# A change to a kernel

A Trainium2 kernel in raw Bass. Each change is traced through the code before it is run; then its result is given, and at the end why.

## The inputs

From the reference program:

~~~python
kernel_name = 'mk_conv_seq_d4_conv_nchw128_r2_38d5db'
~~~

The reference program's inputs, by name, type and shape:

~~~text
x: float32 [32, 64, 56, 56]
L0_conv_w1: float32 [64, 64, 3, 3]
L0_conv_gamma1: float32 [64]
L0_conv_beta1: float32 [64]
L0_conv_w2: float32 [64, 64, 3, 3]
L0_conv_gamma2: float32 [64]
L0_conv_beta2: float32 [64]
L1_conv_ln_g: float32 [64]
L1_conv_ln_b: float32 [64]
L1_conv_in_proj_w: float32 [64, 16]
L1_conv_conv_w: float32 [32, 4]
L1_conv_conv_b: float32 [32]
L1_conv_x_proj_w: float32 [33, 32]
L1_conv_dt_proj_w: float32 [32, 1]
L1_conv_dt_proj_b: float32 [32]
L1_conv_A_log: float32 [32, 16]
L1_conv_D: float32 [32]
L1_conv_out_proj_w: float32 [16, 32]
L2_conv_W1: float32 [32, 4, 64]
L2_conv_b1: float32 [32, 4]
L2_conv_W2: float32 [32, 4, 4, 3, 3]
L2_conv_b2: float32 [32, 4]
L2_conv_W3: float32 [32, 64, 4]
L2_conv_b3: float32 [32, 64]
L3_conv_k_td: float32 [9, 64, 64]
L3_conv_k_dt: float32 [9, 64, 64]
L3_conv_k_lr: float32 [9, 64, 64]
L3_conv_k_rl: float32 [9, 64, 64]
~~~

## The kernel

This version passes the check below. Parts that the changes do not touch are left out, as marked.

~~~python
from contextlib import ExitStack
import concourse.bass as bass
from concourse import mybir
ALU = mybir.AluOpType
ACT = mybir.ActivationFunctionType
F32 = mybir.dt.float32
BF16 = mybir.dt.bfloat16
F32R = mybir.dt.float32r
P = 128
C = 64
HC = 4
GR = 4
DI = 32
NS = 16
H = W = 56
HW = H * W
HALF = W // 2
PIX = H * HALF
KW = 9
KS = 5
PADS = 2
EPS = 1e-5
PE_AT = {1: ["last3"], 2: ["bc0"], 3: ["bc1"], 5: ["project", "lnc"], 7: ["sum0", "lnv", "tap0"], 8: ["tap1"],
         9: ["tap2", "tap3"], 10: ["z"], 11: ["sum1", "dt"], 14: ["sum2"]}
ACT_AT = {5: ["bc0"], 6: ["bc1"], 7: ["relu"], 8: ["cast0"], 9: ["lnc"], 10: ["evacuate"], 11: ["lnv", "cast1"],
          13: ["shift"], 14: ["silu", "u", "z", "exp"], 15: ["dt"]}
DVE_AT = {2: ["min"], 3: ["add_x", "gate"], 6: ["rest0"], 8: ["rest1"], 9: ["scale"]}
POOL_AT = {0: ["delta_log"], 2: ["delta_u"]}
SP_AT = {5: ["copy"], 7: ["part0"], 9: ["part1"], 10: ["part2"], 11: ["store"]}
LEAD = {"du": 3, "decay": 4, "drive": 1}
TASKS = [{"tap0": "u"}.get(n, n) for j in range(16) for n in PE_AT.get(j, ())
         if n[:2] in ("bc", "ln", "z", "dt") or n == "tap0"]
SLOTS = 8
PACK_A = [("conv1", 6 * P), ("conv2", 6 * P), ("halves", P), ("vecs", 5)]
PACK_C = [("conv_in", 2 * P), ("gate_in", 2 * P), ("taps", 4 * P), ("spread_bc", 2 * P), ("select_d", 4 * P),
          ("reduce_n", 4 * DI), ("skip", P), ("proj_out", C), ("residual", 2 * C),
          ("centre", P), ("average", P), ("dt_rows", 2 * P), ("vecs", 6), ("a_log", 16)]
PACK_D = [("w1b1", C + 1), ("w2", 9 * P), ("w3", C), ("ident", C), ("b3", C), ("ones", 1), ("b2", 1)]
PACK_S = [("scan", 4 * KS * P)]
def columns(pack):
    at, out = 0, {}
    for name, n in pack:
        out[name] = (at, at + n)
        at += n
    return out, at
def build(nc, x, pack_a, pack_c, pack_d, pack_s, out):
    N = x.shape[0]
    PAIRS = N // 2
    QT = 4
    QR = HALF // QT
    QN = QR * W
    T = 448
    TR = T // W
    KT = HW // T
    ST = 2 * KT
    UN = 4 * GR
    GRP = N // 2
    CH = GRP // 2
# ... lines 59 to 63 left out
    y1 = nc.dram_tensor("y1_pairs", (N, P, PIX), F32, kind="Internal").ap()
    y2 = nc.dram_tensor("y2_nchw", (N, C, H, W), F32, kind="Internal").ap()
    copies = nc.dram_tensor("delta_copy", (2, P, T), F32, kind="Internal").ap()
    x3 = nc.dram_tensor("x3_column_pairs", (N, P, H, HALF + 1), F32, kind="Internal").ap()
    with ExitStack() as ctx:
        def sem(name):
            return ctx.enter_context(nc.semaphore(name))
        def sb(stack, name, shape, dt=F32):
            return stack.enter_context(nc.sbuf_tensor(name, shape, dt))
        ps = ctx.enter_context(nc.psum_tensor("ps", [P, 8, 512], F32))
# ... lines 74 to 108 left out
            dlt = sb(m, "dlt", [P, 2, T])
# ... lines 110 to 118 left out
        with ExitStack() as m:
# ... lines 120 to 126 left out
            R = sb(m, "R", [P, GRP, PIX])
# ... lines 128 to 130 left out
        def barrier(e, k):
            e.drain().then_inc(phase_done, 1)
            e.wait_ge(phase_done, 5 * k)
        def conv_sems(s):
            return {n: sem(f"{s}_{n}") for n in (
                "weights_ready", "in_loaded0", "in_loaded1", "padded", "high", "split",
                "conv_done", "psum_free",
                "stored0", "stored1", "out_ready", "stat_chain", "stat_mean", "stat_halves",
                "stat_var", "stat_rstd")}
        sa, sbm = conv_sems("a"), conv_sems("b")
        pads_zeroed = sem("pads_zeroed")
        S = {n: sem("c_" + n) for n in (
# ... lines 143 to 149 left out
        spread_in = [sem(f"c_spread_in{i}") for i in range(SLOTS)]
        D = {n: sem("d_" + n) for n in (
            "loaded0", "loaded1", "zeroed", "gates", "prep_mm", "prep_v", "bias_ready", "conv_done", "evacuated",
            "mm0", "mm1", "row0", "row1", "copied0", "copied1", "stored0", "stored1")}
        def vec_a(i):
            return wa[:, ca["vecs"][0] + i:ca["vecs"][0] + i + 1]
        def vec_c(i):
            return wc[:, cc["vecs"][0] + i:cc["vecs"][0] + i + 1]
        def wcs(name, i, n):
            a = cc[name][0] + i * n
            return wc[:, a:a + n]
        SCALE1, SHIFT1, SCALE2, SHIFT2 = 10, 11, 12, 13
        def col(i, n=1):
            return bn[:, i:i + n]
        def conv_pe(pe, s, layer):
            pe.wait_ge(s["weights_ready"], 1)
            with pe.Fori(0, PAIRS) as i:
                for b in range(2):
                    pe.wait_ge(s["split"], i * 2 + (b + 1))
                    for q in range(QT):
                        pe.wait_ge(s["psum_free"], i * 8 + b * QT + q + 1)
# ... lines 171 to 177 left out
        def split_high(v, s, n, b, ready, count):
            v.wait_ge(ready, count)
            if not isinstance(n, int) or n:
                v.wait_ge(s["conv_done"], n * 4)
            v.tensor_copy(xparts[:, b, 0, :, :], xpad[:, b, :, :]).then_inc(s["high"], 1)
        def split_low(v, s, n, b):
            v.wait_ge(s["high"], n + 1)
            v.tensor_tensor(xparts[:, b, 1, :, :], xpad[:, b, :, :], xparts[:, b, 0, :, :].bitcast(F32), ALU.subtract)\
                .then_inc(s["split"], 1)
        def conv_dve(v, s, ready, i, b, last=False):
            n = i * 2 + b
            for q in range(QT):
                if q == 0 and not last:
                    split_high(v, s, n + 1, 1 - b, *ready(i + b, 1 - b))
                if q == 2 and not last:
                    split_low(v, s, n + 1, 1 - b)
                v.wait_ge(s["conv_done"], n * 4 + (q + 5))
                if q == 0:
                    v.wait_ge(s[f"stored{b}"], i * s["store_steps"] + 16)
                v.tensor_copy(yout[:, b, q * QN:(q + 1) * QN], ps[:, b * QT + q, 0:QN]).then_inc(s["out_ready"], 1)
                v.bn_stats(stats[:, i * 8 + (b * QT + q), :], ps[:, b * QT + q, 0:QN]).then_inc(s["psum_free"], 1)
        def convs_dve(v, s, ready):
            split_high(v, s, 0, 0, *ready(0, 0))
            split_low(v, s, 0, 0)
            with v.Fori(0, PAIRS - 1) as i:
                for b in range(2):
                    conv_dve(v, s, ready, i, b)
            conv_dve(v, s, ready, PAIRS - 1, 0)
            conv_dve(v, s, ready, PAIRS - 1, 1, last=True)
        def batch_stats(v, s, g0, scale, shift):
            n = [0]
            def step(ins):
                n[0] += 1
                ins.then_inc(s["stat_chain"], 1)
                v.wait_ge(s["stat_chain"], n[0])
            v.wait_ge(s["psum_free"], 8 * PAIRS + 8)
            step(v.bn_aggr(col(0, 2), stats[:, :, :]))
            step(v.tensor_copy(col(2), col(0)))
            v.scalar_tensor_tensor(col(3), col(0), col(0), col(1), ALU.mult, ALU.add).then_inc(s["stat_mean"], 1)
            v.wait_ge(s["stat_halves"], 1)
            step(v.tensor_copy(col(4, 2), ps[:, 0, 0:2]))
            step(v.tensor_scalar(col(6), col(4), -1.0, None, ALU.mult))
            v.scalar_tensor_tensor(col(7), col(4), col(6), col(5), ALU.mult, ALU.add).then_inc(s["stat_var"], 1)
            v.wait_ge(s["stat_rstd"], 2)
            step(v.tensor_scalar(col(7), col(7), EPS, -0.5, ALU.add, ALU.mult))
# ... lines 223 to 227 left out
        def rstd_act(a, s):
            a.wait_ge(s["stat_var"], 1)
            a.activation(col(14), col(7), ACT.Ln, bias=vec_a(4)).then_inc(s["stat_rstd"], 1)
            a.wait_ge(s["stat_rstd"], 1)
            a.activation(col(8), col(14), ACT.Exp, scale=-0.5).then_inc(s["stat_rstd"], 1)
        def halves_pe(pe, s):
            pe.wait_ge(s["stat_mean"], 1)
            pe.matmul(ps[:, 0, 0:2], wa[:, ca["halves"][0]:ca["halves"][1]], col(2, 2),
                      start=True, stop=True).then_inc(s["stat_halves"], 1)
        sa["store_steps"], sbm["store_steps"] = 16, 32
        UB = [0, 1, 2, 0, 1, 2, 0, 1, 2, 3, 0, 1, 2, 3]
        assert len(UB) == ST
        BC = ["bc0", "bc1"]
        AHEAD = [(n, k) for k in range(6) for n in ("lnc", "lnv")] + [(n, 0) for n in ["u", "z", "dt"] + BC] + \
            [(n, 1) for n in ("u", "z", "dt")]
        BASE = len(AHEAD)
        AT = {}
        for t in range(ST):
            for name in TASKS:
                if not name.startswith("ln") or t == 0 or t >= 8:
                    AT[(t, name)] = len(AT)
        TMP = len(AT)
        assert TMP % 2 == 0
        DU_BANK, TMP_BANK, Y_BANK, O_BANK = 0, 5, 7, 7
        class Step:
            def __init__(self, p, t):
                self.p, self.t, self.ahead = p, t, False
                self.tile = p * ST + t
                self.next = p * ST + (t + 1)
                self.next_u = UB[(t + 1) % ST]
                self.par = (t + 1) % 2
                ft = (t + 2) % ST
                self.far = p * ST + (t + 2)
                self.far_s, self.far_k, self.far_u = ft // KT, ft % KT, UB[ft]
                self.far_xn = (p + (t + 2) // ST) * KT + ft % KT + 1
                self.has_ln = t == 0 or t >= 8
                self.ln = p * KT + 6 if t == 0 else p * KT + (KT + t - 8)
                self.ln_k = 6 if t == 0 else t - 8
                self.ln_pair = p if t == 0 else (p + 1) % PAIRS
                self.ln_out = p * ST if t == 0 else p * ST + t
            def tmp(self, name):
                i = AT[(self.t, name)]
                return self.p * TMP + (i + BASE), (i + BASE) % 2
            def two_back(self, name):
                order = [n for n in TASKS if not n.startswith("ln") or self.has_ln]
                i = order.index(name) - 2
                if i < 0:
                    return order[i], self.next - 1 if order[i].startswith("bc") else self.far - 1
                back = order[i]
                return back, self.next if back.startswith("bc") else self.ln if back.startswith("ln") else self.far
        class Ahead:
            def __init__(self, k):
                self.k, self.ahead = k, True
                self.par, self.next, self.next_u = 0, 0, 0
                self.far, self.far_s, self.far_k, self.far_u, self.far_xn = k, 0, k, UB[k], k + 1
                self.ln, self.ln_k, self.ln_pair, self.ln_out = k, k, 0, 0
            def tmp(self, name):
                i = AHEAD.index((name, self.k))
                return i, i % 2
            def two_back(self, name):
                i = AHEAD.index((name, self.k)) - 2
                return AHEAD[i] if i >= 0 else None
        def wait_bank(pe, st, name):
            back = st.two_back(name)
            if back is None:
                return
            back, n = back
            if back.startswith("bc"):
                pe.wait_ge(S["bc_ready"], n * 2 + int(back[2:]) + 1)
            elif back.startswith("ln"):
                pe.wait_ge(S["squared" if back == "lnc" else "var_copied"], n + 1)
            elif back == "z":
                pe.wait_ge(S["sz_ready"], n + 2)
            else:
                pe.wait_ge(S[{"u": "u_ready", "dt": "d_relu"}[back]], n + 1)
        def tmp_pe(pe, st, name, emit):
            n, bank = st.tmp(name)
            wait_bank(pe, st, name)
            emit(ps[:, TMP_BANK + bank, 0:T]).then_inc(S["tmp_done"], 1)
        def conv_tap(pe, st, k):
            n, bank = st.tmp("u")
            if k == 0:
                wait_bank(pe, st, "u")
                pe.wait_ge(S["xn_ready"], st.far_xn)
            a = st.far_k * T + k
            mm = pe.matmul(ps[:, TMP_BANK + bank, 0:T], wtap[:, st.far_s, k, :], xn[:, a:a + T],
                           start=(k == 0), stop=(k == 3))
            if k == 3:
                mm.then_inc(S["tmp_done"], 1)
        def pe_task(pe, st, name):
            if name == "z":
                def emit(o):
                    a = st.far_k * T + 3
                    return pe.matmul(o, wcs("gate_in", st.far_s, P), xn[:, a:a + T], start=True, stop=True)
            elif name == "dt":
                pe.wait_ge(S["u_ready"], st.far + 1)
                def emit(o):
                    return pe.matmul(o, wdt[:, :], u[:, st.far_u, :], start=True, stop=True)
            elif name.startswith("bc"):
                def emit(o):
                    return pe.matmul(o, wcs("spread_bc", int(name[2:]), P), u[:, st.next_u, :], start=True, stop=True)
            elif name == "lnc":
                pe.wait_ge(S["x_relu"], st.ln + 1)
                def emit(o):
                    return pe.matmul(o, wcs("centre", 0, P), xres[:, :], start=True, stop=True)
            else:
                pe.wait_ge(S["squared"], st.ln + 1)
                def emit(o):
                    return pe.matmul(o, wcs("average", 0, P), xsq[:, :], start=True, stop=True)
            tmp_pe(pe, st, name, emit)
        def act_task(a, st, name):
            n, bank = st.tmp(name)
            src = ps[:, TMP_BANK + bank, 0:T]
            a.wait_ge(S["tmp_done"], n + 1)
            if name == "u":
                if not st.ahead:
                    a.wait_ge(S["y_gated"], st.tile + 2)
                a.activation(u[:, st.far_u, :], src, ACT.Silu, bias=vec_c(2)).then_inc(S["u_ready"], 1)
            elif name == "z":
                a.activation(sz[:, st.far_u, :], src, ACT.Silu).then_inc(S["sz_ready"], 1)
            elif name == "dt":
                if not st.ahead or st.k:
                    a.wait_ge(S["delta"], st.far)
                a.activation(dabs[:, :], src, ACT.Abs, bias=vec_c(3)).then_inc(S["d_abs"], 1)
                a.activation(drelu[:, :], src, ACT.Relu, bias=vec_c(3)).then_inc(S["d_relu"], 1)
                a.wait_ge(S["d_abs"], st.far + 1)
                a.activation(dexp[:, :], dabs[:, :], ACT.Exp, scale=-1.0).then_inc(S["d_exp"], 1)
                a.wait_ge(S["d_exp"], st.far + 1)
                a.activation(dln[:, :], dexp[:, :], ACT.Ln, bias=1.0).then_inc(S["d_ln"], 1)
                a.activation(dw[:, :], dexp[:, :], ACT.Identity, bias=1.0).then_inc(S["d_w"], 1)
                a.wait_ge(S["d_w"], st.far + 1)
                a.activation(dq[:, :], dw[:, :], ACT.Identity, bias=vec_c(4)).then_inc(S["d_q"], 1)
            elif name.startswith("bc"):
                if not st.ahead:
                    a.wait_ge(S["prod_done"], st.tile * UN + UN)
                a.copy(bsp[:, st.par, int(name[2:]), :], src).then_inc(S["bc_ready"], 1)
            elif name == "lnc":
                if not (st.ahead and st.k == 0):
                    a.wait_ge(S["scaled"], st.ln)
                a.copy(xcen[:, :], src).then_inc(S["centred"], 1)
                a.activation(xsq[:, :], src, ACT.Square).then_inc(S["squared"], 1)
            else:
                a.activation(xvar[:, :], src, ACT.Ln, bias=vec_c(5)).then_inc(S["var_copied"], 1)
                a.wait_ge(S["var_copied"], st.ln + 1)
                a.activation(xrstd[:, :], xvar[:, :], ACT.Exp, scale=-0.5).then_inc(S["rstd"], 1)
        def ln_load(sp, st):
            if not (st.ahead and st.k == 0):
                sp.wait_ge(S["x_summed"], st.ln)
            a = st.ln_k * T
            for dst, src in ((lnx, x), (lny, y2)):
                v = src.rearrange("(g n) c h w -> g (n c) (h w)", n=2)
                sp.dma_start(dst[:, :], v[st.ln_pair, :, a:a + T]).then_inc(S["ln_loaded"], 16)
        def ln_sum(v, st):
            v.wait_ge(S["ln_loaded"], (st.ln + 1) * 32)
            if not (st.ahead and st.k == 0):
                v.wait_ge(S["x_relu"], st.ln)
            v.scalar_tensor_tensor(xsum[:, :], lny[:, :], col(SCALE2), lnx[:, :], ALU.mult, ALU.add)\
                .then_inc(S["x_summed"], 1)
        def ln_relu(a, st):
            a.wait_ge(S["x_summed"], st.ln + 1)
            if not (st.ahead and st.k == 0):
                a.wait_ge(S["centred"], st.ln)
            a.activation(xres[:, :], xsum[:, :], ACT.Relu, bias=col(SHIFT2)).then_inc(S["x_relu"], 1)
        def ln_scale(v, st):
            v.wait_ge(S["rstd"], st.ln + 1)
            if not (st.ahead and st.k == 0):
                v.wait_ge(S["xn_ready"], st.ln)
            v.scalar_tensor_tensor(xg[:, :], xcen[:, :], vec_c(0), xrstd[:, :], ALU.mult, ALU.mult)\
                .then_inc(S["scaled"], 1)
        def ln_shift(a, st):
            a.wait_ge(S["scaled"], st.ln + 1)
            if not st.ahead:
                a.wait_ge(S["out_mm"], st.ln_out + 2)
            k = st.ln_k * T + 3
            a.activation(xn[:, k:k + T], xg[:, :], ACT.Identity, bias=vec_c(1)).then_inc(S["xn_ready"], 1)
        def delta_log(g, st):
            if not st.ahead:
                g.wait_ge(S["delta"], st.next)
            g.wait_ge(S["d_q"], st.next + 1)
            g.tensor_tensor(ds2[:, :], dexp[:, :], dq[:, :], ALU.subtract).then_inc(S["d_s2"], 1)
            g.wait_ge(S["d_s2"], st.next + 1)
            g.tensor_tensor(ds1[:, :], dln[:, :], ds2[:, :], ALU.add).then_inc(S["d_s1"], 1)
        def delta_min(v, st):
            v.wait_ge(S["d_s1"], st.next + 1)
            v.tensor_tensor(ds1[:, :], ds1[:, :], dexp[:, :], ALU.min).then_inc(S["d_min"], 1)
        def delta_times_u(g, st):
            if not st.ahead:
                g.wait_ge(S["dlt_stored"], st.next * 16)
                g.wait_ge(S["split"], st.next)
            g.wait_ge(S["d_min"], st.next + 1)
            g.tensor_tensor(dlt[:, 0, :], ds1[:, :], drelu[:, :], ALU.add).then_inc(S["delta"], 1)
            g.wait_ge(S["delta"], st.next + 1)
            g.wait_ge(S["u_ready"], st.next + 1)
            g.tensor_tensor(dlt[:, 1, :], dlt[:, 0, :], u[:, st.next_u, :], ALU.mult).then_inc(S["delta_u"], 1)
        def cast_part(a, st, part):
            if part == 0:
                a.wait_ge(S["delta_u"], st.next + 1)
                if not st.ahead:
                    a.wait_ge(S["stacked"], st.next * 192)
                src = dlt[:, 1, :]
            else:
                a.wait_ge(S["rest"], st.next + 1)
                src = rest[:, :]
            a.copy(parts[:, part, :], src).then_inc(S["cast"], 1)
        def rest_of(v, st, part):
            v.wait_ge(S["cast"], st.next * 2 + part + 1)
            if part == 0:
                v.tensor_tensor(rest[:, :], dlt[:, 1, :], parts[:, 0, :], ALU.subtract).then_inc(S["rest"], 1)
            else:
                v.tensor_tensor(parts[:, 2, :], rest[:, :], parts[:, 1, :], ALU.subtract).then_inc(S["split"], 1)
        def stack_part(sp, st, part):
            if not st.ahead and part == 0:
                sp.wait_ge(S["du_spread"], (st.next - 1) * UN + 1)
                sp.sem_inc(S["gates"], 1)
            if part < 2:
                sp.wait_ge(S["cast"], st.next * 2 + (part + 1))
            else:
                sp.wait_ge(S["split"], st.next + 1)
            for grp in range(GR):
                sp.dma_start(stack[DI * part:DI * (part + 1), st.par, grp, :],
                             parts[DI * grp:DI * (grp + 1), part, :]).then_inc(S["stacked"], 16)
        def copy_delta(sp, st):
            sp.wait_ge(S["delta"], st.next + 1)
            sp.dma_start(copies[st.par], dlt[:, 0, :]).then_inc(S["dlt_stored"], 16)
        def load_spread(sp, st, j):
            b, grp = j // GR, j % GR
            if j == 0:
                sp.wait_ge(S["dlt_stored"], st.tile * 16 + 16)
                sp.sem_inc(S["gates"], 1)
            sp.wait_ge(S["scan_done"], st.tile * UN + j + 1)
            lo = DI * grp + 8 * b
            src = copies[st.t % 2, lo:lo + 8].partition_broadcast(NS)
            sp.dma_start(da[:, j % SLOTS, :], src).then_inc(spread_in[j % SLOTS], 16)
        def unit(st, j):
            return (st, j) if j < UN else (Step(st.p, st.t + 1) if st.t + 1 < ST else Step(st.p + 1, 0), j - UN)
        def spread_du(pe, st, j):
            b, grp = j // GR, j % GR
            if j == 0:
                pe.wait_ge(S["stacked"], (st.tile + 1) * 192)
            pe.wait_ge(S["scan_done"], st.tile * UN + j + 5)
            pe.matmul(ps[:, DU_BANK + j % 4, 0:T], seld[0:96, b, :], stack[:, st.t % 2, grp, :],
                      start=True, stop=True).then_inc(S["du_spread"], 1)
        def decay(a, st, j):
            a.wait_ge(spread_in[j % SLOTS], st.tile * (UN // SLOTS * 16) + (j // SLOTS + 1) * 16)
            a.activation(da[:, j % SLOTS, :], da[:, j % SLOTS, :], ACT.Exp, scale=nega[:, j:j + 1])\
                .then_inc(S["exp_done"], 1)
        def drive(v, st, j):
            n = st.tile * UN + j
            v.wait_ge(S["du_spread"], n + 2)
            if j == 0:
                v.wait_ge(S["bc_ready"], st.tile * 2 + 1)
            du = ps[:, DU_BANK + j % 4, 0:T]
            v.tensor_tensor(du, du, bsp[:, st.t % 2, 0, :], ALU.mult).then_inc(S["dbu_done"], 1)
        def scan(v, st, j):
            n = st.tile * UN + j
            v.wait_ge(S["exp_done"], n + 3)
            v.wait_ge(S["dbu_done"], n + 3)
            v.wait_ge(S["prod_done"], n + 1)
            first = st.t % KT == 0
            v.tensor_tensor_scan(hs[:, j, :], da[:, j % SLOTS, :], ps[:, DU_BANK + j % 4, 0:T],
                                 0.0 if first else hs[:, j, T - 1:T], ALU.mult, ALU.add)\
                .then_inc(S["scan_done"], 1)
        def times_c(g, st, j):
            n = st.tile * UN + j
            g.wait_ge(S["scan_done"], n + 9)
            if j == 0:
                g.wait_ge(S["bc_ready"], st.tile * 2 + 2)
            if j % GR == 0:
                g.wait_ge(S["y_summed"], st.tile * 4 + j // GR + 3)
            g.tensor_tensor(prod[:, j % 8, :], hs[:, j, :], bsp[:, st.t % 2, 1, :], ALU.mult)\
                .then_inc(S["prod_done"], 1)
        def sum_states(pe, tile, b, ub=None):
            if b == 0:
                pe.wait_ge(S["y_gated"], tile + 2)
                pe.wait_ge(S["out_evac"], tile * 2 + 3)
                pe.matmul(ps[:, Y_BANK, 0:T], wcs("skip", 0, P), u[:, ub, :], start=True, stop=False)
            for grp in range(GR):
                pe.wait_ge(S["prod_done"], tile * UN + b * GR + grp + 17)
                mm = pe.matmul(ps[DI * grp:DI * (grp + 1), Y_BANK, 0:T], wcs("reduce_n", b, DI),
                               prod[:, (b * GR + grp) % 8, :], start=False, stop=(b == 3))
            mm.then_inc(S["y_summed"], 1)
        def gate(v, tile, ub):
            v.wait_ge(S["y_summed"], tile * 4 + 8)
            v.wait_ge(S["out_mm"], tile + 2)
            v.wait_ge(S["sz_ready"], tile + 2)
            v.tensor_tensor(yg[:, :], ps[:, Y_BANK, 0:T], sz[:, ub, :], ALU.mult).then_inc(S["y_gated"], 1)
        def project_out(pe, tile, s, k):
            pe.wait_ge(S["y_gated"], tile + 3)
            pe.wait_ge(S["out_evac"], tile * 2 + 3)
            for odd, lo in ((1, 0), (0, C)):
                o = ps[lo:lo + C, O_BANK, 0:T // 2]
                pe.matmul(o, wcs("proj_out", 0, C), yg[:, odd:T:2], start=True, stop=False)
                mm = pe.matmul(o, wcs("residual", s, C), xn[:, 3 + k * T + odd:3 + k * T + T:2], start=False, stop=True)
            mm.then_inc(S["out_mm"], 1)
        def evacuate(a, tile, par, n_before):
            a.wait_ge(S["out_mm"], tile + 3)
            a.wait_ge(S[f"out_stored{par}"], n_before * 16 + 16)
            for half, slot in ((0, 1), (1, 0)):
                src = ps[C * half:C * half + C, O_BANK, 0:T // 2].rearrange("p (r j) -> p r j", j=HALF)
                a.copy(otile[C * half:C * half + C, par, :, slot:slot + HALF], src).then_inc(S["out_evac"], 1)
        def store(sp, tile, par, img, k):
            sp.wait_ge(S["out_evac"], tile * 2 + 5)
            sp.dma_start(x3[img, :, k * TR:(k + 1) * TR, :], otile[:, par, :, :]).then_inc(S[f"out_stored{par}"], 16)
        def ended(p, t):
            tile = p * ST + (t - 1)
            tt = (t - 1) % ST
            par = tt % 2
            before = p * KT + (t // 2 if par else (t - 1) // 2)
            img = (p * 2 + (N - 1)) % N if t == 0 else p * 2 + tt // KT
            return tile, UB[tt], tt // KT, tt % KT, par, before, img
        COPIES = 1 + 55 + 28 + 1 + 110
        def steps_of(direction):
            return {0: (1, 55), 1: (56, 110), 2: (112, 166), 3: (167, 221)}[direction]
# ... lines 541 to 557 left out
        def position(d, m):
            return {0: m, 1: 110 - m, 2: m - 111, 3: 221 - m}[d] if isinstance(m, int) else \
                (m if d == 0 else 110 - m if d == 1 else m - 111 if d == 2 else 221 - m)
        def mms_before(d, m):
            return m - 1 if d < 2 else m - 2
        block = ctx.enter_context(nc.Block())
        @block.sync
        def _(sp):
            sp.dma_start(wa[:, :], pack_a).then_inc(pack_in, 16)
            sp.wait_ge(pads_zeroed, 1)
            def load_x(i, b):
                im = i * 2 + b
                rows = x[im].rearrange("c (r two) w -> c r two w", two=2)
                sp.dma_start(xpad[0:C, b, 1:HALF + 1, 1:W + 1], rows[:, :, 1, :]).then_inc(sa[f"in_loaded{b}"], 16)
                sp.dma_start(xpad[C:P, b, 0:HALF, 1:W + 1], rows[:, :, 0, :]).then_inc(sa[f"in_loaded{b}"], 16)
            load_x(0, 0)
            load_x(0, 1)
            with sp.Fori(0, PAIRS - 1) as i:
                for b in range(2):
                    sp.wait_ge(sa["split"], i * 2 + (b + 1))
                    load_x(i + 1, b)
            barrier(sp, 1)
            sp.dma_start(yin[:, 0, :], y1[0]).then_inc(sbm["in_loaded0"], 16)
            sp.dma_start(yin[:, 1, :], y1[1]).then_inc(sbm["in_loaded1"], 16)
            with sp.Fori(0, PAIRS - 1) as i:
                for b in range(2):
                    sp.wait_ge(sbm["padded"], i * 4 + (b + 1) * 2)
                    sp.dma_start(yin[:, b, :], y1[i * 2 + (2 + b)]).then_inc(sbm[f"in_loaded{b}"], 16)
            barrier(sp, 2)
            sp.dma_start(wc[:, :], pack_c).then_inc(pack_in, 16)
            for k in range(6):
                ln_load(sp, Ahead(k))
            st = Ahead(0)
            copy_delta(sp, st)
            for j in range(SLOTS):
                load_spread(sp, Step(0, 0), j)
            for part in range(3):
                stack_part(sp, st, part)
            with sp.Fori(0, PAIRS) as p:
                for t in range(ST):
                    st = Step(p, t)
                    tile, ub, s, k, par, before, img = ended(p, t)
                    if st.has_ln:
                        ln_load(sp, st)
                    for j in range(UN):
                        load_spread(sp, *unit(st, j + SLOTS))
                        for name in SP_AT.get(j, ()):
                            if name == "copy":
                                copy_delta(sp, st)
                            elif name == "store":
                                store(sp, tile, par, img, k)
                            else:
                                stack_part(sp, st, int(name[4:]))
            tile, ub, s, k, par, before, img = ended(PAIRS, 0)
            store(sp, tile, par, N - 1, k)
            sp.wait_ge(S["out_stored1"], (before + 2) * 16)
            sp.wait_ge(S["out_stored0"], (before + 1) * 16)
            barrier(sp, 3)
            sp.dma_start(wd[:, :], pack_d).then_inc(pack_in, 16)
            sp.dma_start(ws[:, :], pack_s).then_inc(pack_in, 16)
            sp.wait_ge(D["zeroed"], 1)
            with sp.Fori(0, N // 2) as i:
                for b in range(2):
                    sp.wait_ge(D["conv_done"], i * 8 + b * QT + 4)
                    sp.dma_start(xpad3[:, b, 1:H + 1, :], x3[i * 2 + b]).then_inc(D[f"loaded{b}"], 16)
        @block.tensor
        def _(pe):
            conv_pe(pe, sa, 0)
# ... lines 626 to 631 left out
            pe.matmul(ps[:, 0, 0:P], wcs("dt_rows", 0, P)[0:HC, :], wcs("dt_rows", 1, P)[0:HC, :],
                      start=True, stop=True).then_inc(S["wdt_mm"], 1)
            pe.wait_ge(S["ready"], 4)
            for k in range(6):
                st = Ahead(k)
                pe_task(pe, st, "lnc")
                pe_task(pe, st, "lnv")
            st = Ahead(0)
            for k in range(4):
                conv_tap(pe, st, k)
            for name in ["z", "dt"] + BC:
                pe_task(pe, st, name)
            st = Ahead(1)
            for k in range(4):
                conv_tap(pe, st, k)
            pe_task(pe, st, "z")
            pe_task(pe, st, "dt")
            for b in range(3):
                sum_states(pe, -1, b, UB[-1])
            for j in range(LEAD["du"]):
                spread_du(pe, Step(0, 0), j)
            with pe.Fori(0, PAIRS) as p:
                for t in range(ST):
                    st = Step(p, t)
                    tile, ub, s, k, par, before, img = ended(p, t)
                    for j in range(UN):
                        spread_du(pe, *unit(st, j + LEAD["du"]))
                        for name in PE_AT.get(j, ()):
                            if name == "project":
                                project_out(pe, tile, s, k)
                            elif name == "last3":
                                sum_states(pe, tile, 3)
                            elif name.startswith("sum"):
                                sum_states(pe, st.tile, int(name[3:]), UB[t])
                            elif name.startswith("tap"):
# ... lines 667 to 697 left out
                pe.sem_inc(D["gates"], 1)
# ... lines 699 to 709 left out
                def body(d, m, mi, half):
                    for ch in range(2):
                        if mi == 1:
                            pe.wait_ge(D[f"copied{ch}"], g * COPIES + 1)
                        else:
                            pe.wait_ge(D[f"row{ch}"], g * 220 + mms_before(d, m) + 1)
                        for s in range(KS):
                            w0 = (d * KS + s) * P
                            mm = pe.matmul(ps[:, 2 * ch + mi % 2, 0:CH * HALF], ws[:, w0:w0 + P],
                                           pv[:, ch, (mi - 1) % 4, :, s:s + HALF], start=(s == 0), stop=(s == KS - 1))
                        mm.then_inc(D[f"mm{ch}"], 1)
                def columns_start():
                    for ch in range(2):
                        pe.wait_ge(D[f"copied{ch}"], g * COPIES + 85)
                    pe.sem_inc(D["gates"], 1)
                scan_loops(pe, body, columns_start)
        @block.scalar
        def _(a):
# ... lines 728 to 732 left out
            def store_y1(i, b):
                a.wait_ge(sa["out_ready"], i * 8 + (b + 1) * QT)
                a.dma_start(y1[i * 2 + b], yout[:, b, :]).then_inc(sa[f"stored{b}"], 16)
# ... lines 736 to 738 left out
            for b in range(2):
                a.wait_ge(sa[f"stored{b}"], 16 * PAIRS + 16)
            rstd_act(a, sa)
            barrier(a, 1)
            def norm(i, b, first):
                a.wait_ge(sbm[f"in_loaded{b}"], (i + 1) * 16)
                if not first:
                    a.wait_ge(sbm["split"], i * 2 + (b - 1))
                for half, slot in ((0, 1), (1, 0)):
                    o = slice(C * half, C * half + C)
                    a.activation(xpad[o, b, slot:slot + HALF, 1:W + 1],
                                 yin[o, b, :].rearrange("p (r w) -> p r w", w=W), ACT.Relu,
                                 bias=bn[o, SHIFT1:SHIFT1 + 1], scale=bn[o, SCALE1:SCALE1 + 1]).then_inc(sbm["padded"], 1)
            def put(i, b):
                a.wait_ge(sbm["out_ready"], i * 8 + (b + 1) * QT)
                rows = y2[i * 2 + b].rearrange("c (r two) w -> c r two w", two=2)
                for half, odd in ((0, 1), (1, 0)):
                    a.dma_start(rows[:, :, odd, :], yout[C * half:C * half + C, b, :].rearrange("p (r w) -> p r w", w=W))\
                        .then_inc(sbm[f"stored{b}"], 16)
# ... lines 758 to 765 left out
            for b in range(2):
                a.wait_ge(sbm[f"stored{b}"], 32 * PAIRS + 16)
            rstd_act(a, sbm)
            barrier(a, 2)
            a.wait_ge(pack_in, 32)
            a.preload_act_table_set("natural_log_exp_and_others")
            a.activation(nega[:, :], wcs("a_log", 0, UN), ACT.Exp).then_inc(S["prep"], 1)
            a.wait_ge(S["prep"], 1)
            a.activation(nega[:, :], nega[:, :], ACT.Copy, scale=-1.0).then_inc(S["ready"], 1)
            a.wait_ge(S["ready"], 4)
            for k in range(6):
                st = Ahead(k)
                ln_relu(a, st)
                act_task(a, st, "lnc")
                act_task(a, st, "lnv")
                ln_shift(a, st)
            for k in range(2):
                st = Ahead(k)
                a.preload_act_table_set("silu_and_others")
                act_task(a, st, "u")
                act_task(a, st, "z")
                a.preload_act_table_set("natural_log_exp_and_others")
                act_task(a, st, "dt")
                if k == 0:
                    for name in BC:
                        act_task(a, st, name)
            st = Ahead(0)
            for part in range(2):
                cast_part(a, st, part)
            for j in range(LEAD["decay"]):
                decay(a, Step(0, 0), j)
            with a.Fori(0, PAIRS) as p:
                for t in range(ST):
                    st = Step(p, t)
                    tile, ub, s, k, par, before, img = ended(p, t)
                    for j in range(UN):
                        decay(a, *unit(st, j + LEAD["decay"]))
                        for name in ACT_AT.get(j, ()):
                            if name == "silu":
                                a.preload_act_table_set("silu_and_others")
# ... lines 806 to 822 left out
            with a.Fori(0, 2) as g:
# ... lines 824 to 827 left out
                def body(d, m, mi, half):
                    r = position(d, m)
                    for ch in range(2):
                        im = slice(ch * CH, (ch + 1) * CH)
                        new = pv[:, ch, mi % 4, :, PADS:PADS + HALF]
                        if d == 0:
                            a.wait_ge(D[f"row{ch}"], g * 220 + m + 1)
                            a.copy(R[:, im, bass.ds(r * HALF, HALF)], new).then_inc(D[f"copied{ch}"], 1)
                        elif d == 1:
                            if mi % 2:
# ... lines 838 to 848 left out
                        else:
                            a.wait_ge(D[f"row{ch}"], g * 220 + mms_before(d, m) + 2)
                            a.wait_ge(D[f"copied{ch}"], g * COPIES + (m - 28 if d == 3 else 85))
                            dst = R[:, im, :].rearrange("p n (j w) -> p n j w", w=W)
                            a.copy(dst[:, :, :, bass.ds(r, 1)].rearrange("p n j w -> p n (j w)"), new)\
                                .then_inc(D[f"copied{ch}"], 1)
                        if mi == 110:
                            a.wait_ge(D[f"copied{ch}"], g * COPIES + 56 + 28)
                            src = R[:, im, :].rearrange("p n (j w) -> p n j w", w=W)
                            a.copy(pv[:, ch, 3, :, PADS:PADS + HALF], src[:, :, :, 0]).then_inc(D[f"copied{ch}"], 1)
                scan_loops(a, body)
                for ch in range(2):
                    a.wait_ge(D[f"copied{ch}"], (g + 1) * COPIES)
                    a.sem_inc(D["gates"], 1)
# ... lines 863 to 871 left out
        def _(v):
# ... lines 873 to 898 left out
            v.sem_inc(S["exp_done"], 2)
            v.sem_inc(S["dbu_done"], 2)
            v.sem_inc(S["scan_done"], 8)
            v.sem_inc(S["prod_done"], 16)
            for name in ("du_spread", "y_gated", "out_mm", "sz_ready", "out_evac"):
                v.sem_inc(S[name], 1)
            for par in range(2):
                v.sem_inc(S[f"out_stored{par}"], 16)
            for k in range(6):
                st = Ahead(k)
                ln_sum(v, st)
                ln_scale(v, st)
            st = Ahead(0)
            delta_min(v, st)
            for part in range(2):
                rest_of(v, st, part)
            for j in range(LEAD["drive"]):
                drive(v, Step(0, 0), j)
            with v.Fori(0, PAIRS) as p:
                for t in range(ST):
                    st = Step(p, t)
                    tile, ub, s, k, par, before, img = ended(p, t)
                    for j in range(UN):
                        drive(v, *unit(st, j + LEAD["drive"]))
                        scan(v, st, j)
                        for name in DVE_AT.get(j, ()):
                            if name == "min":
                                delta_min(v, st)
                            elif name == "gate":
                                gate(v, tile, ub)
                            elif name.startswith("rest"):
                                rest_of(v, st, int(name[4]))
                            elif name == "add_x":
# ... lines 932 to 948 left out
            def step(ins):
                n[0] += 1
                ins.then_inc(D["prep_v"], 1)
                v.wait_ge(D["prep_v"], n[0])
# ... lines 953 to 956 left out
            def tap(part, ky, kx):
                i = ky * 3 + kx
                return ps[part, 2 + i // 5, (i % 5) * C:(i % 5 + 1) * C]
# ... lines 960 to 974 left out
            def drop(part, rows, cols, taps, op):
                for i in taps:
                    ap = bmap[part, rows, cols]
                    step(v.tensor_scalar(ap, ap, bt[part, i:i + 1], None, op))
# ... lines 979 to 988 left out
            with v.Fori(0, 2) as g:
                for ch in range(2):
                    v.wait_ge(D[f"stored{ch}"], g * CH * 32 + 16)
                    v.sem_inc(D["gates"], 1)
# ... lines 993 to 1001 left out
                def copied_by(d, m, mi, half):
                    if d == 0:
                        return m - 3
                    if d == 1:
                        return half + 27 + mi % 2
                    if mi == 167:
                        return 139
                    return m - 30
# ... lines 1010 to 1024 left out
                def columns_start():
                    for ch in range(2):
                        v.wait_ge(D[f"copied{ch}"], g * COPIES + 85)
                    v.sem_inc(D["gates"], 1)
                scan_loops(v, body, columns_start)
        @block.gpsimd
        def _(g):
            barrier(g, 1)
            barrier(g, 2)
            g.memset(prod[:, :, :], 0.0)
            g.memset(sz[:, 3, :], 0.0).then_inc(S["ready"], 1)
            g.wait_ge(S["ready"], 4)
            st = Ahead(0)
            delta_log(g, st)
            delta_times_u(g, st)
            with g.Fori(0, PAIRS) as p:
                for t in range(ST):
                    st = Step(p, t)
                    for j in range(UN):
                        times_c(g, st, j)
                        for name in POOL_AT.get(j, ()):
                            if name == "delta_log":
                                delta_log(g, st)
                            else:
                                delta_times_u(g, st)
            barrier(g, 3)
def pack(np, parts, layout):
    cols, n = columns(layout)
    out = np.zeros((P, n), np.float32)
    for name, a in parts.items():
        lo, hi = cols[name]
        out[:a.shape[0], lo:hi] = a.reshape(a.shape[0], hi - lo)
    return out
def pair_blocks(np, w, rows):
    o = np.zeros((2, C, 3, 2, 2, C), np.float32)
    for ab, kin, kout, ky in ((0, 0, 1, 0), (0, 1, 0, 0), (0, 1, 1, 1), (1, 0, 0, 1), (1, 0, 1, 2), (1, 1, 0, 2)):
        for kx in range(3):
            o[kin, :, kx, ab, kout, :] = w[ky, kx]
    return o.reshape(P, 6 * P)
def scan_blocks(np, k):
    o = np.zeros((2, C, KS, 2, C), np.float32)
    for s in range(KS):
        for kin in range(2):
            for kout in range(2):
                tap = 2 * (s - 2) + (1 - kin) - (1 - kout) + 4
                if 0 <= tap < KW:
                    o[kin, :, s, kout, :] = k[tap]
    return o.reshape(P, KS * P)
def lay_out(np, a):
    eye = np.eye(C, dtype=np.float32)
    two = lambda v: np.concatenate([v, v])[:, None]
    c1, c2 = a["L0_conv_w1"].transpose(2, 3, 1, 0), a["L0_conv_w2"].transpose(2, 3, 1, 0)
    pa = pack(np, {
        "conv1": pair_blocks(np, c1, 0), "conv2": pair_blocks(np, c2, 0),
        "halves": np.tile(eye / 2, (2, 2)),
# ... lines 1080 to 1086 left out
    bc = np.zeros((GR, 4, HC, 2, 2, NS, HC, 2), np.float32)
# ... lines 1088 to 1129 left out
    pd = pack(np, {
        "w1b1": np.concatenate([a["L2_conv_W1"].reshape(P, C), a["L2_conv_b1"].reshape(P, 1)], 1),
        "w2": w2.reshape(P, 9 * P), "w3": a["L2_conv_W3"].transpose(0, 2, 1).reshape(P, C),
        "ident": np.tile(eye, (2, 1)), "b3": a["L2_conv_b3"], "ones": np.ones((P, 1), np.float32),
# ... lines 1134 to 1137 left out
def kernel(**inputs):
    import numpy as _np
    import concourse.bacc as _bacc
    from concourse import mybir as _mybir
    from concourse.bass_utils import run_bass_kernel_spmd as _run
    nc = _bacc.Bacc("TRN2", target_bir_lowering=False, num_devices=1)
    arrays = lay_out(_np, {k: _np.asarray(v) for k, v in inputs.items()})
    aps = [nc.dram_tensor(f"in_{n}", v.shape, _mybir.dt.float32, kind="ExternalInput").ap() for n, v in arrays.items()]
    out = nc.dram_tensor("out_0", arrays["x"].shape, _mybir.dt.float32, kind="ExternalOutput").ap()
    build(nc, *aps, out)
    r = _run(nc, [{f"in_{n}": v for n, v in arrays.items()}], core_ids=[0])
    return r.results[0]["out_0"]
~~~

## The check

Each version is built for the chip and then run in the instruction-level simulator with its race detector on. The run must end, and the outputs must be finite and agree with the reference within bounds. A version can fail by a data race, a semaphore race, a deadlock, NaN or inf, wrong values, a read of memory that it has not written, or a refusal by the build. The simulator fills memory that was never written with NaN and refuses most reads of bytes that still belong to an earlier tile.

## Change 1, to the kernel above

~~~diff
--- before.py
+++ after.py
@@ -20,17 +20,17 @@
 KS = 5
 PADS = 2
 EPS = 1e-5
-PE_AT = {1: ["last3"], 2: ["bc0"], 3: ["bc1"], 5: ["project", "lnc"], 7: ["sum0", "lnv", "tap0"], 8: ["tap1"],
-         9: ["tap2", "tap3"], 10: ["z"], 11: ["sum1", "dt"], 14: ["sum2"]}
-ACT_AT = {5: ["bc0"], 6: ["bc1"], 7: ["relu"], 8: ["cast0"], 9: ["lnc"], 10: ["evacuate"], 11: ["lnv", "cast1"],
-          13: ["shift"], 14: ["silu", "u", "z", "exp"], 15: ["dt"]}
-DVE_AT = {2: ["min"], 3: ["add_x", "gate"], 6: ["rest0"], 8: ["rest1"], 9: ["scale"]}
-POOL_AT = {0: ["delta_log"], 2: ["delta_u"]}
-SP_AT = {5: ["copy"], 7: ["part0"], 9: ["part1"], 10: ["part2"], 11: ["store"]}
-LEAD = {"du": 3, "decay": 4, "drive": 1}
+PE_AT = {0: ["tap0"], 1: ["last3", "tap1"], 2: ["tap2", "tap3"], 3: ["z"], 4: ["project"], 5: ["lnc"], 6: ["bc0"],
+         7: ["dt"], 8: ["sum0", "bc1"], 9: ["lnv"], 11: ["sum1"], 14: ["sum2"]}
+ACT_AT = {0: ["cast0"], 2: ["relu"], 3: ["cast1"], 5: ["silu", "u", "z", "exp"], 6: ["evacuate"], 7: ["lnc"], 8: ["bc0"],
+          9: ["dt"], 10: ["dt2", "bc1"], 11: ["lnv"], 14: ["shift"]}
+DVE_AT = {0: ["add_x"], 1: ["rest0"], 3: ["gate"], 4: ["rest1"], 11: ["scale"], 12: ["min"]}
+POOL_AT = {11: ["delta_log"], 12: ["delta_u"]}
+SP_AT = {1: ["copy"], 4: ["part0"], 8: ["part1"], 10: ["part2"], 12: ["store"]}
+LEAD = {"du": 3, "decay": 4, "drive": 1, "load": 11}
+SLOTS = 16
 TASKS = [{"tap0": "u"}.get(n, n) for j in range(16) for n in PE_AT.get(j, ())
          if n[:2] in ("bc", "ln", "z", "dt") or n == "tap0"]
-SLOTS = 8
 PACK_A = [("conv1", 6 * P), ("conv2", 6 * P), ("halves", P), ("vecs", 5)]
 PACK_C = [("conv_in", 2 * P), ("gate_in", 2 * P), ("taps", 4 * P), ("spread_bc", 2 * P), ("select_d", 4 * P),
           ("reduce_n", 4 * DI), ("skip", P), ("proj_out", C), ("residual", 2 * C),
@@ -246,6 +246,7 @@
             for name in TASKS:
                 if not name.startswith("ln") or t == 0 or t >= 8:
                     AT[(t, name)] = len(AT)
+        ORDER = list(AT)
         TMP = len(AT)
         assert TMP % 2 == 0
         DU_BANK, TMP_BANK, Y_BANK, O_BANK = 0, 5, 7, 7
@@ -261,7 +262,7 @@
                 self.far_s, self.far_k, self.far_u = ft // KT, ft % KT, UB[ft]
                 self.far_xn = (p + (t + 2) // ST) * KT + ft % KT + 1
                 self.has_ln = t == 0 or t >= 8
-                self.ln = p * KT + 6 if t == 0 else p * KT + (KT + t - 8)
+                self.ln = p * KT + 6 if t == 0 else p * KT + (t - 1 if t > 0 else t + 6)
                 self.ln_k = 6 if t == 0 else t - 8
                 self.ln_pair = p if t == 0 else (p + 1) % PAIRS
                 self.ln_out = p * ST if t == 0 else p * ST + t
@@ -269,12 +270,10 @@
                 i = AT[(self.t, name)]
                 return self.p * TMP + (i + BASE), (i + BASE) % 2
             def two_back(self, name):
-                order = [n for n in TASKS if not n.startswith("ln") or self.has_ln]
-                i = order.index(name) - 2
-                if i < 0:
-                    return order[i], self.next - 1 if order[i].startswith("bc") else self.far - 1
-                back = order[i]
-                return back, self.next if back.startswith("bc") else self.ln if back.startswith("ln") else self.far
+                i = AT[(self.t, name)] - 2
+                t, back = ORDER[i]
+                st = Step(self.p, t if i >= 0 else t - ST)
+                return back, st.next if back.startswith("bc") else st.ln if back.startswith("ln") else st.far
         class Ahead:
             def __init__(self, k):
                 self.k, self.ahead = k, True
@@ -336,9 +335,10 @@
                     return pe.matmul(o, wcs("average", 0, P), xsq[:, :], start=True, stop=True)
             tmp_pe(pe, st, name, emit)
         def act_task(a, st, name):
-            n, bank = st.tmp(name)
-            src = ps[:, TMP_BANK + bank, 0:T]
-            a.wait_ge(S["tmp_done"], n + 1)
+            if name != "dt2":
+                n, bank = st.tmp(name)
+                src = ps[:, TMP_BANK + bank, 0:T]
+                a.wait_ge(S["tmp_done"], n + 1)
             if name == "u":
                 if not st.ahead:
                     a.wait_ge(S["y_gated"], st.tile + 2)
@@ -352,6 +352,7 @@
                 a.activation(drelu[:, :], src, ACT.Relu, bias=vec_c(3)).then_inc(S["d_relu"], 1)
                 a.wait_ge(S["d_abs"], st.far + 1)
                 a.activation(dexp[:, :], dabs[:, :], ACT.Exp, scale=-1.0).then_inc(S["d_exp"], 1)
+            elif name == "dt2":
                 a.wait_ge(S["d_exp"], st.far + 1)
                 a.activation(dln[:, :], dexp[:, :], ACT.Ln, bias=1.0).then_inc(S["d_ln"], 1)
                 a.activation(dw[:, :], dexp[:, :], ACT.Identity, bias=1.0).then_inc(S["d_w"], 1)
@@ -401,24 +402,27 @@
             k = st.ln_k * T + 3
             a.activation(xn[:, k:k + T], xg[:, :], ACT.Identity, bias=vec_c(1)).then_inc(S["xn_ready"], 1)
         def delta_log(g, st):
-            if not st.ahead:
-                g.wait_ge(S["delta"], st.next)
-            g.wait_ge(S["d_q"], st.next + 1)
+            if not (st.ahead and st.k == 0):
+                g.wait_ge(S["delta"], st.far)
+            g.wait_ge(S["d_q"], st.far + 1)
             g.tensor_tensor(ds2[:, :], dexp[:, :], dq[:, :], ALU.subtract).then_inc(S["d_s2"], 1)
-            g.wait_ge(S["d_s2"], st.next + 1)
+            g.wait_ge(S["d_s2"], st.far + 1)
             g.tensor_tensor(ds1[:, :], dln[:, :], ds2[:, :], ALU.add).then_inc(S["d_s1"], 1)
         def delta_min(v, st):
-            v.wait_ge(S["d_s1"], st.next + 1)
+            v.wait_ge(S["d_s1"], st.far + 1)
             v.tensor_tensor(ds1[:, :], ds1[:, :], dexp[:, :], ALU.min).then_inc(S["d_min"], 1)
         def delta_times_u(g, st):
-            if not st.ahead:
-                g.wait_ge(S["dlt_stored"], st.next * 16)
-                g.wait_ge(S["split"], st.next)
-            g.wait_ge(S["d_min"], st.next + 1)
+            if not (st.ahead and st.k == 0):
+                g.wait_ge(S["dlt_stored"], st.far * 16)
+                g.sem_inc(S["gates"], 1)
+                g.wait_ge(S["split"], st.far)
+                g.sem_inc(S["gates"], 1)
+            g.wait_ge(S["d_min"], st.far + 1)
             g.tensor_tensor(dlt[:, 0, :], ds1[:, :], drelu[:, :], ALU.add).then_inc(S["delta"], 1)
-            g.wait_ge(S["delta"], st.next + 1)
-            g.wait_ge(S["u_ready"], st.next + 1)
-            g.tensor_tensor(dlt[:, 1, :], dlt[:, 0, :], u[:, st.next_u, :], ALU.mult).then_inc(S["delta_u"], 1)
+            g.wait_ge(S["delta"], st.far + 1)
+            g.sem_inc(S["gates"], 1)
+            g.wait_ge(S["u_ready"], st.far + 1)
+            g.tensor_tensor(dlt[:, 1, :], dlt[:, 0, :], u[:, st.far_u, :], ALU.mult).then_inc(S["delta_u"], 1)
         def cast_part(a, st, part):
             if part == 0:
                 a.wait_ge(S["delta_u"], st.next + 1)
@@ -447,14 +451,18 @@
                 sp.dma_start(stack[DI * part:DI * (part + 1), st.par, grp, :],
                              parts[DI * grp:DI * (grp + 1), part, :]).then_inc(S["stacked"], 16)
         def copy_delta(sp, st):
+            if not st.ahead:
+                sp.wait_ge(S["exp_done"], st.tile * UN + 2)
+                sp.sem_inc(S["gates"], 1)
             sp.wait_ge(S["delta"], st.next + 1)
             sp.dma_start(copies[st.par], dlt[:, 0, :]).then_inc(S["dlt_stored"], 16)
-        def load_spread(sp, st, j):
+        def load_spread(sp, st, j, first=False):
             b, grp = j // GR, j % GR
             if j == 0:
                 sp.wait_ge(S["dlt_stored"], st.tile * 16 + 16)
                 sp.sem_inc(S["gates"], 1)
-            sp.wait_ge(S["scan_done"], st.tile * UN + j + 1)
+            if not first:
+                sp.wait_ge(S["scan_done"], (st.tile - 1) * UN + (j + 9))
             lo = DI * grp + 8 * b
             src = copies[st.t % 2, lo:lo + 8].partition_broadcast(NS)
             sp.dma_start(da[:, j % SLOTS, :], src).then_inc(spread_in[j % SLOTS], 16)
@@ -589,8 +597,8 @@
                 ln_load(sp, Ahead(k))
             st = Ahead(0)
             copy_delta(sp, st)
-            for j in range(SLOTS):
-                load_spread(sp, Step(0, 0), j)
+            for j in range(LEAD["load"]):
+                load_spread(sp, Step(0, 0), j, first=True)
             for part in range(3):
                 stack_part(sp, st, part)
             with sp.Fori(0, PAIRS) as p:
@@ -600,7 +608,7 @@
                     if st.has_ln:
                         ln_load(sp, st)
                     for j in range(UN):
-                        load_spread(sp, *unit(st, j + SLOTS))
+                        load_spread(sp, *unit(st, j + LEAD["load"]))
                         for name in SP_AT.get(j, ()):
                             if name == "copy":
                                 copy_delta(sp, st)
@@ -610,6 +618,8 @@
                                 stack_part(sp, st, int(name[4:]))
             tile, ub, s, k, par, before, img = ended(PAIRS, 0)
             store(sp, tile, par, N - 1, k)
+            for j in range(LEAD["load"]):
+                sp.wait_ge(spread_in[j], (PAIRS * ST + 1) * 16)
             sp.wait_ge(S["out_stored1"], (before + 2) * 16)
             sp.wait_ge(S["out_stored0"], (before + 1) * 16)
             barrier(sp, 3)
@@ -646,6 +656,8 @@
                 conv_tap(pe, st, k)
             pe_task(pe, st, "z")
             pe_task(pe, st, "dt")
+            pe.wait_ge(S["d_relu"], 2)
+            pe.wait_ge(S["sz_ready"], 3)
             for b in range(3):
                 sum_states(pe, -1, b, UB[-1])
             for j in range(LEAD["du"]):
@@ -786,6 +798,7 @@
                 act_task(a, st, "z")
                 a.preload_act_table_set("natural_log_exp_and_others")
                 act_task(a, st, "dt")
+                act_task(a, st, "dt2")
                 if k == 0:
                     for name in BC:
                         act_task(a, st, name)
@@ -912,6 +925,7 @@
             delta_min(v, st)
             for part in range(2):
                 rest_of(v, st, part)
+            delta_min(v, Ahead(1))
             for j in range(LEAD["drive"]):
                 drive(v, Step(0, 0), j)
             with v.Fori(0, PAIRS) as p:
@@ -1037,6 +1051,8 @@
             st = Ahead(0)
             delta_log(g, st)
             delta_times_u(g, st)
+            delta_log(g, Ahead(1))
+            delta_times_u(g, Ahead(1))
             with g.Fori(0, PAIRS) as p:
                 for t in range(ST):
                     st = Step(p, t)
~~~

### Trace

**1. The diff, hunk by hunk.**
- Schedules: PE, ACT, DVE, Pool and SP slots move. `LEAD["load"] = 11` is new. `SLOTS` goes 8 to 16, touching `da` and `spread_in`.
- `ORDER`, `self.ln`, `two_back`: reuse waits for PSUM banks 5 and 6.
- `act_task`: "dt" is split into "dt" and "dt2".
- `delta_log`, `delta_min`, `delta_times_u`: `next` becomes `far`, touching `ds1`, `ds2`, `dlt`.
- `copy_delta`: a wait on `exp_done`. `load_spread`: a new `scan_done` count and `first`.
- Prologues: 11 loads, PE waits on `d_relu` and `sz_ready`, a second delta on Pool and DVE. SP gains a final drain on `spread_in`.

**2. Task numbering.** KT = 3136/448 = 7 and ST = 14. TASKS is u, z, lnc, bc0, dt, bc1, lnv. Steps 0 and 8..13 have 7 tasks and the other seven have 5, so TMP = 84, which is even. BASE = 12 + 8 = 20. ACT consumes u, z (j5), lnc (7), bc0 (8), dt (9), bc1 (10), lnv (11), the same order as PE. The four taps of u have no other tmp task between them.

**3. Does `self.ln` survive a negative t?** For t ≥ 8 the old value KT+t-8 equals t-1. `Step(p, -1)` gives 7p+5, and step 13 of the previous pair gives 7(p-1)+12 = 7p+5. The values agree.

**4. Bank reuse on the first trip.** At p=0, t=0, u goes back to (13, bc1), so it waits `bc_ready` ≥ 2. The real earlier user is z of `Ahead(1)`. Going by the task's own wait alone that would be a hole; `pe.wait_ge(S["sz_ready"], 3)` (initial 1 plus two) closes it. Task z waits `var_copied` ≥ 6, and its real predecessor dt(1) is closed by `pe.wait_ge(S["d_relu"], 2)`. Middle trip, t=5: u goes back to dt of t=4 and waits `d_relu` ≥ 7, that dt's far+1. At t=9, lnv goes back to dt and dt goes back to lnc (`squared`), both already read by ACT.

**5. Sixteen slots of `da`.** `scan_done` starts at 8, so unit n-16 has finished at n-7. The wait `(st.tile - 1) * UN + (j + 9)` equals 16·tile+j-7, exactly that. The first 11 loads use fresh slots. Loop unit 11 waits for 4, already met. The decay wait becomes 16·tile+16, one load per slot and tile. Each load follows the previous scan, so no two loads of one slot are in flight on one semaphore.

**6. DRAM `copies`.** Tile t's loads are issued at step t-1 (units 0..10, from SP j5) and step t (11..15, to j4). The copy for t+1 at SP j1 overwrites the parity read by tile t-1. `wait_ge(S["exp_done"], st.tile * UN + 2)`, with initial 2, requires every decay of tile t-1, hence every landed load. Unit 0 of t+1 waits `dlt_stored` ≥ (t+2)·16, supplied at j1.

**7. The deeper delta pipeline.** At step t, Pool works on far = t+2. It waits `dlt_stored` ≥ 16(t+2) and `split` ≥ t+2; SP j1 and DVE j4 of this step produce them. `split` implies rest0 and cast0 are finished with `dlt[:, 1]`. `delta` ≥ far protects `ds1` and `ds2`. ACT dt waits `delta` ≥ t+2 (Pool, step t-1), so `dexp`, `drelu`, `dln`, `dq` are no longer read. Prologue: `Ahead(1)` waits `dlt_stored` 16, `split` 1, `d_q` 2, `d_min` 2. DVE issues `delta_min(v, Ahead(1))` after both rests, so `split` arrives first. With eight pairs, at the last step far = 113 waits for 113 copies and 113 splits, and next = 112 supplies both.

**8. `parts` and `stack`.** cast0 at j0 waits `delta_u` ≥ t+2 (step t-1, or `Ahead(1)` at t=0) and `stacked` ≥ 192(t+1), all twelve DMAs of tile t. `stack` parity waits `du_spread` ≥ 16t+1, all units of t-1. PE reads next's stack from j13, after SP j10.

**9. `u`, `sz`, `bsp`, `xn`.** Equal UB values are at least three tiles apart, and u waits `y_gated` ≥ t+2, the gate of tile t-1. `bsp` waits prod of all t-1 units. Tap0 at t=12 needs `xn_ready` 7p+8, produced at t=8; t=4 needs 7p+7, from t=0. At t=8 the shift to block 0 waits `out_mm` ≥ n+2, the projection of tile 7. The taps precede that projection on PE, and the Trainium skill states that matmuls complete in program order.

**10. Bank 7.** last3 (PE j1), gate (DVE j3), project (PE j4, `y_gated` ≥ t+2), evacuate (ACT j6), sum0 (PE j8, `out_evac` ≥ 2t+3 = 1+2(t+1)). Each handover is waited for.

**11. Can a step block itself?** relu (ACT j2) needs add_x (DVE j0). cast1 (ACT j3) needs rest0 (DVE j1). u (ACT j5) needs taps (PE j2) and gate (DVE j3), which needs last3 (PE j1) and Pool's j15 of t-1. PE dt (j7) needs u (ACT j5) and lnc (ACT j7), fed by PE j5. `times_c` unit 8 needs sum0 (PE j8), whose `spread_du` of unit 11 needs scan 7. scale (DVE j11) needs lnv (PE j9, ACT j11). Pool j11 needs dt2 (ACT j10). DVE min j12 needs Pool j11, and Pool j12 needs DVE j12 after scan 12. No edge returns later than its source. ACT decay of unit 15 (j11) needs SP j4, whose wait is on scan of the previous tile.

**12. Tables and tail.** silu, u, z, exp stand together at ACT j5, and decay of that j comes first, under the log/exp set. SP now waits `spread_in[0..10]` ≥ (PAIRS·ST+1)·16, exactly the loads issued. `gates` has no printed waiter in this phase.

**13. Space and hidden lines.** `da` grows by 8·448·4 = 14336 bytes per partition. Its allocation line is left out, so no exact total forms. The buffers, most of whose allocation lines are left out, likely come to no more than 180 to 190 KiB against about 208 KiB usable. The ACT dispatch that must pass "dt2" on is also left out.

**14. Weighing.** No printed line shows a fault. The riskiest new access is the Pool write of `dlt` one tile further ahead, closed by `g.wait_ge(S["dlt_stored"], st.far * 16)` and `g.wait_ge(S["split"], st.far)`. The first bank reuse is closed by the two added PE waits. Residual risk is space and unprinted dispatch. The forecast is a pass.

Verdict before the run: it passes the check (chance of passing: 79 in 100).

### Result

The version passed the check. It also gave the right result on a Trainium2 chip.

## Why change 1 passed

A near version failed with a data race:

~~~text
RaceCondition: Single-core race (core 0)
WRITE(delta_copy) without proper synchronization with prior op READ(delta_copy) that updates c_spread_in15 to 32, but this WRITE only waited on c_spread_in15 >= 16. Both are SDMA packets (numbered per (queue, engine) ring, over the whole run, in the order their producers registered them): prior is packets on HWDGE queue of SP (qSPDynamicHW) engines 0,1,2,3,4,5,6,7,8,9,10,11,12,13,14,15 (#171 on engine 0); current is packets on HWDGE queue of SP (qSPDynamicHW) engines 0,1,2,3,4,5,6,7,8,9,10,11,12,13,14,15 (#198 on engine 0): the two DMAs spray these bytes over their engines differently (or the  [cut]
[cut]
~~~

From that version to this one:

~~~diff
--- before.py
+++ after.py
@@ -452,4 +452,7 @@
                              parts[DI * grp:DI * (grp + 1), part, :]).then_inc(S["stacked"], 16)
         def copy_delta(sp, st):
+            if not st.ahead:
+                sp.wait_ge(S["exp_done"], st.tile * UN + 2)
+                sp.sem_inc(S["gates"], 1)
             sp.wait_ge(S["delta"], st.next + 1)
             sp.dma_start(copies[st.par], dlt[:, 0, :]).then_inc(S["dlt_stored"], 16)
~~~

The place most easily broken is the two-deep DRAM buffer `copies`. At step t, `copy_delta` writes tile t+1 into the half that tile t-1's `load_spread` DMAs read. It now stands at SP j1, where SP's latest load wait, for unit 12, covers only scan 12 of tile t-1. Load 15 of that tile is issued, and without the added wait nothing at step 2 proves it landed.

`sp.wait_ge(S["exp_done"], st.tile * UN + 2)` closes this. The count starts at 2, so it demands every decay through tile t-1, and each decay first waited for its load's `spread_in`.

The near version lacks exactly this wait. Its message names a write of `delta_copy` against a read that brings `c_spread_in15` to 32, with only 16 waited for. That read is tile 1's unit 15. The write is likely tile 3's copy, at step 2, where the added wait is 34 (2 plus 32 decays).

The rule comes from the message and the DMA page: issuing from one queue orders a later DMA's write after an earlier DMA's read only within one engine's ring, and these two DMAs spread the bytes over their engines differently, so the reader's completion must be waited for. In the original kernel the copy stood at j5, after unit 13's load wait on `scan_done`, 16t+14. With 8 initial, that covers all of tile t-1. Harm on a chip in the near version: not run.

The trace in hindsight. The forecast was right. Step 6 decides it: it names the overwritten parity and the `exp_done` wait that the near version lacks. Recounted, the 84 tasks, the base of 20, the slot wait n-7, the `dlt_stored` and `split` counts and the bank 7 handovers hold. Step 7's "far = 113" assumes eight pairs, where N = 32 gives sixteen and far = 225; the relation between far and the copies made holds for any count. Step 13's "180 to 190 KiB" is an estimate over left-out allocations, and the dispatch of "dt2" was unseen; the pass settles both doubts. Step 14 ranks the `dlt` write as riskiest, whereas the near run points to `copies`, which step 6 had already closed.

To carry over. When a DMA write into a double-buffered DRAM area is moved earlier in the schedule or its readers get more slots, count whether the waits before it cover the last reader's completion, since issue order on the same queue puts the write after the read only within one engine's ring.
